# State-space scan pipeline rework: decay factors to SBUF, C rows to PSUM, one scan per step, B product two steps ahead, layer-norm scaling moved to ScalarE

A Trainium2 kernel in Tile, reviewed for correctness before it was run.

## The reference

~~~python
import numpy as np
import jax
import jax.numpy as jnp
def _softmax(x, axis=-1):
    return jax.nn.softmax(x, axis=axis)
def _gelu(x):
    return jax.nn.gelu(x, approximate=True)
def _silu(x):
    return jax.nn.silu(x)
def _sigmoid(x):
    return jax.nn.sigmoid(x)
def _layernorm(x, axis=-1, eps=1e-05):
    m = jnp.mean(x, axis=axis, keepdims=True)
    v = jnp.var(x, axis=axis, keepdims=True)
    return (x - m) / jnp.sqrt(v + eps)
def _scatter_add(tgt, idx, src, axis=0):
    return tgt.at[idx].add(src)
def _segment_sum(src, seg, n):
    return jax.ops.segment_sum(src, seg, n)
kernel_name = 'mk_decoder_preln_d1_seqx_r4_e0db53'
def setup_inputs(seed: int=0):
    np.random.seed(seed)
    _w = jnp.asarray
    def _rec_inputs():
        import jax
        import jax.numpy as jnp
        _rk = jax.random.key(seed)
        x = 7.22e-05 + 1 * jax.random.normal(jax.random.fold_in(_rk, 1), (64, 128, 512), jnp.float32)
        _lenS = 128 - jax.random.randint(jax.random.fold_in(_rk, 7), (64,), 0, max(1, 128 // 4) + 1, jnp.int32)
        _lenS2 = 128 - jax.random.randint(jax.random.fold_in(_rk, 8), (64,), 0, max(1, 128 // 4) + 1, jnp.int32)
        _ctx_2048P = jax.random.normal(jax.random.fold_in(_rk, 11), (64, 16, 512), jnp.float32)
        _ctx_2048c = jax.random.dirichlet(jax.random.fold_in(_rk, 511), 0.3 * jnp.ones((16,), jnp.float32), (64, 128))
        _ctx_2048t = jnp.einsum('bsk,bkd->bsd', _ctx_2048c, _ctx_2048P)
        _ctx_2048t = _ctx_2048t * jax.lax.rsqrt(jnp.mean(jnp.square(_ctx_2048t)) + 1e-12) * 0.953939
        ctx_2048 = 4.13588e-05 + 0.999923 * (_ctx_2048t + 0.3 * jax.random.normal(jax.random.fold_in(_rk, 611), (64, 128, 512), jnp.float32))
        return (x, ctx_2048)
    x, ctx_2048 = _rec_inputs()
    def _L0_attn_setup():
        import jax, jax.numpy as jnp
        import numpy as np
        B, L, H, I, N, R, K = (2, 256, 512, 1024, 16, 128, 4)
        key = jax.random.key(seed)
        ks = jax.random.split(key, 8)
        sc = lambda k, shape, s: jax.random.normal(k, shape, dtype=jnp.float32) * s
        x = jax.random.normal(ks[0], (B, L, H), dtype=jnp.float32)
        in_proj_w = sc(ks[1], (2 * I, H), 0.02)
        conv_w = sc(ks[2], (I, 1, K), 0.2)
        conv_b = jnp.zeros((I,), jnp.float32)
        x_proj_w = sc(ks[3], (R + 2 * N, I), 0.02)
        dt_proj_w = sc(ks[4], (I, R), 0.05)
        dt_proj_b = sc(ks[5], (I,), 0.5) - 2.0
        A_log = jnp.log(jnp.broadcast_to(jnp.arange(1, N + 1, dtype=jnp.float32)[None, :], (I, N)))
        D = jnp.ones((I,), jnp.float32)
        out_proj_w = sc(ks[6], (H, I), 0.02)
        return dict(x=x, in_proj_w=in_proj_w, conv_w=conv_w, conv_b=conv_b, x_proj_w=x_proj_w, dt_proj_w=dt_proj_w, dt_proj_b=dt_proj_b, A_log=A_log, D=D, out_proj_w=out_proj_w)
    _L0_attn_all = _L0_attn_setup()
    _L0_attn_in = {k: v for k, v in _L0_attn_all.items() if k in ('in_proj_w', 'conv_w', 'conv_b', 'x_proj_w', 'dt_proj_w', 'dt_proj_b', 'A_log', 'D', 'out_proj_w')}
    del _L0_attn_all
    def _L0_xattn_setup():
        import jax, jax.numpy as jnp
        import numpy as np
        N, E, T, H = (8, 128, 512, 8)
        key = jax.random.key(seed)
        ks = jax.random.split(key, 6)
        s = 1.0 / np.sqrt(E)
        return {'mask': jax.random.normal(ks[0], (N, E, T), jnp.float32), 'encodings': jax.random.normal(ks[1], (N, E, T), jnp.float32), 'w_in': jax.random.normal(ks[2], (3 * E, E), jnp.float32) * s, 'b_in': jnp.zeros((3 * E,), jnp.float32), 'w_out': jax.random.normal(ks[3], (E, E), jnp.float32) * s, 'b_out': jnp.zeros((E,), jnp.float32), 'w_ct': jax.random.normal(ks[4], (E, E), jnp.float32) * s, 'b_ct': jnp.zeros((E,), jnp.float32), 'local_size': 64}
    _L0_xattn_all = _L0_xattn_setup()
    _L0_xattn_in = {k: v for k, v in _L0_xattn_all.items() if k in ('w_in', 'b_in', 'w_out', 'b_out', 'w_ct', 'b_ct')}
    del _L0_xattn_all
    def _L0_ffn_setup():
        import jax, jax.numpy as jnp
        import numpy as np
        H = 512
        E = 8
        K = 2
        I = 16
        key = jax.random.key(seed)
        k1, k2, k3, k4 = jax.random.split(key, 4)
        B, T = (2, 1024)
        x = jax.random.normal(k1, (B, T, H), dtype=jnp.float32)
        router_w = jax.random.normal(k2, (E, H), dtype=jnp.float32) / np.sqrt(H)
        down_w = jax.random.normal(k3, (E, I, H), dtype=jnp.float32) / np.sqrt(H)
        up_w = jax.random.normal(k4, (E, H, I), dtype=jnp.float32) / np.sqrt(I)
        return {'x': x, 'router_w': router_w, 'down_w': down_w, 'up_w': up_w}
    _L0_ffn_all = _L0_ffn_setup()
    _L0_ffn_in = {k: v for k, v in _L0_ffn_all.items() if k in ('router_w', 'down_w', 'up_w')}
    del _L0_ffn_all
    return {'x': x, 'ctx_2048': ctx_2048, 'L0_attn_in_proj_w': _L0_attn_in['in_proj_w'], 'L0_attn_conv_w': _L0_attn_in['conv_w'], 'L0_attn_conv_b': _L0_attn_in['conv_b'], 'L0_attn_x_proj_w': _L0_attn_in['x_proj_w'], 'L0_attn_dt_proj_w': _L0_attn_in['dt_proj_w'], 'L0_attn_dt_proj_b': _L0_attn_in['dt_proj_b'], 'L0_attn_A_log': _L0_attn_in['A_log'], 'L0_attn_D': _L0_attn_in['D'], 'L0_attn_out_proj_w': _L0_attn_in['out_proj_w'], 'L0_xattn_w_in': _L0_xattn_in['w_in'], 'L0_xattn_b_in': _L0_xattn_in['b_in'], 'L0_xattn_w_out': _L0_xattn_in['w_out'], 'L0_xattn_b_out': _L0_xattn_in['b_out'], 'L0_xattn_w_ct': _L0_xattn_in['w_ct'], 'L0_xattn_b_ct': _L0_xattn_in['b_ct'], 'L0_ffn_router_w': _L0_ffn_in['router_w'], 'L0_ffn_down_w': _L0_ffn_in['down_w'], 'L0_ffn_up_w': _L0_ffn_in['up_w']}
def reference(x, ctx_2048, L0_attn_in_proj_w, L0_attn_conv_w, L0_attn_conv_b, L0_attn_x_proj_w, L0_attn_dt_proj_w, L0_attn_dt_proj_b, L0_attn_A_log, L0_attn_D, L0_attn_out_proj_w, L0_xattn_w_in, L0_xattn_b_in, L0_xattn_w_out, L0_xattn_b_out, L0_xattn_w_ct, L0_xattn_b_ct, L0_ffn_router_w, L0_ffn_down_w, L0_ffn_up_w):
    import jax
    import jax.numpy as jnp
    def _L0_attn_ref(x, in_proj_w, conv_w, conv_b, x_proj_w, dt_proj_w, dt_proj_b, A_log, D, out_proj_w):
        import jax, jax.numpy as jnp
        import numpy as np
        B, L, H, I, N, R, K = (2, 256, 512, 1024, 16, 128, 4)
        nI, nK = (conv_w.shape[0], conv_w.shape[2])
        nR = dt_proj_w.shape[1]
        nN = A_log.shape[1]
        proj = jnp.einsum('blh,ph->blp', x, in_proj_w)
        h_in, gate = jnp.split(proj, 2, axis=-1)
        hc = jnp.transpose(h_in, (0, 2, 1))
        hc = jax.lax.conv_general_dilated(hc, conv_w, (1,), [(nK - 1, 0)], dimension_numbers=('NCH', 'OIH', 'NCH'), feature_group_count=nI)
        u = jax.nn.silu(hc + conv_b[None, :, None])
        uT = jnp.transpose(u, (0, 2, 1))
        ssm = jnp.einsum('bli,pi->blp', uT, x_proj_w)
        ts, Bm, Cm = jnp.split(ssm, [nR, nR + nN], axis=-1)
        dt = jax.nn.softplus(jnp.einsum('blr,ir->bli', ts, dt_proj_w) + dt_proj_b)
        A = -jnp.exp(A_log)
        dA = jnp.exp(dt[..., None] * A[None, None])
        dBx = (dt * uT)[..., None] * Bm[:, :, None, :]
        def combine(c1, c2):
            a1, b1 = c1
            a2, b2 = c2
            return (a2 * a1, a2 * b1 + b2)
        _, hstates = jax.lax.associative_scan(combine, (dA, dBx), axis=1)
        y = jnp.einsum('blin,bln->bli', hstates, Cm) + D * uT
        y = y * jax.nn.silu(gate)
        return jnp.einsum('bli,hi->blh', y, out_proj_w)
    def _L0_xattn_ref(mask, encodings, w_in, b_in, w_out, b_out, w_ct, b_ct, local_size):
        import jax, jax.numpy as jnp
        import numpy as np
        N, E, T, H = (8, 128, 512, 8)
        n, e, t = mask.shape
        d = e // H
        x = jnp.transpose(mask, (0, 2, 1))
        qkv = x @ w_in.T + b_in
        q, k, v = jnp.split(qkv, 3, axis=-1)
        q = q.reshape(n, t, H, d)
        k = k.reshape(n, t, H, d)
        v = v.reshape(n, t, H, d)
        scores = jnp.einsum('bqhd,bkhd->bhqk', q, k) / jnp.sqrt(jnp.asarray(d, q.dtype))
        idx = jnp.arange(t)
        band = jnp.abs(idx[:, None] - idx[None, :]) <= local_size
        neg = jnp.asarray(jnp.finfo(scores.dtype).min, scores.dtype)
        scores = jnp.where(band[None, None], scores, neg)
        attn = jax.nn.softmax(scores, axis=-1)
        o = jnp.einsum('bhqk,bkhd->bqhd', attn, v).reshape(n, t, e)
        o = o @ w_out.T + b_out
        o = jnp.transpose(o, (0, 2, 1))
        y = jax.nn.relu(o) * encodings
        out = jnp.einsum('nit,io->not', y, w_ct) + b_ct[None, :, None]
        return out
    def _L0_ffn_ref(x, router_w, down_w, up_w):
        import jax, jax.numpy as jnp
        import numpy as np
        H = 512
        E = 8
        K = 2
        I = 16
        logits = jnp.einsum('bth,eh->bte', x, router_w)
        weights = jax.nn.softmax(logits, axis=-1)
        top_w, top_idx = jax.lax.top_k(weights, K)
        topk_mask = jnp.sum(jax.nn.one_hot(top_idx, E, dtype=x.dtype), axis=-2)
        gate = weights * topk_mask
        h = jnp.einsum('bth,eih->beti', x, down_w)
        a = jax.nn.silu(h)
        expert_out = jnp.einsum('beti,ehi->beth', a, up_w)
        out = jnp.einsum('beth,bte->bth', expert_out, gate)
        return out
    x = x + _L0_attn_ref(_layernorm(x, axis=-1), L0_attn_in_proj_w, L0_attn_conv_w, L0_attn_conv_b, L0_attn_x_proj_w, L0_attn_dt_proj_w, L0_attn_dt_proj_b, L0_attn_A_log, L0_attn_D, L0_attn_out_proj_w)
    x = x + _L0_xattn_ref(_layernorm(x, axis=-1), ctx_2048, L0_xattn_w_in, L0_xattn_b_in, L0_xattn_w_out, L0_xattn_b_out, L0_xattn_w_ct, L0_xattn_b_ct, 64)
    x = x + _L0_ffn_ref(_layernorm(x, axis=-1), L0_ffn_router_w, L0_ffn_down_w, L0_ffn_up_w)
    return x
_drawn_inputs = setup_inputs
def setup_inputs(seed=0):
    import zlib
    import numpy as np
    out = dict(_drawn_inputs(seed))
    spreads = {'L0_attn_conv_b': (0.0, 0.497),
     'L0_attn_D': (1.0, 0.6),
     'L0_xattn_b_in': (0.0, 0.1),
     'L0_xattn_b_out': (0.0, 0.1),
     'L0_xattn_b_ct': (0.0, 0.1)}
    factors = {'L0_attn_x_proj_w': 8.0,
     'L0_attn_dt_proj_w': 8.0,
     'L0_attn_dt_proj_b': 8.0,
     'L0_attn_A_log': 8.0}
    for name, (base, spread) in spreads.items():
        noise = np.random.default_rng([zlib.crc32(name.encode()), seed]).standard_normal(out[name].shape)
        drawn = base * np.exp(spread * noise) if base else spread * noise
        out[name] = jnp.asarray(drawn.astype(out[name].dtype))
    for name, factor in factors.items():
        out[name] = (out[name] * factor).astype(out[name].dtype)
    return out
~~~

## The kernel before

This version passed the check below.

~~~python
from contextlib import ExitStack
import concourse.bass as bass
import concourse.tile as tile
from concourse import mybir
from concourse.masks import make_identity
from concourse._compat import with_exitstack
F32 = mybir.dt.float32
BF16 = mybir.dt.bfloat16
AF = mybir.ActivationFunctionType
ALU = mybir.AluOpType
AX = mybir.AxisListType
PSUM = bass.MemoryType.PSUM
DRAM = bass.MemoryType.DRAM
P = 128
H = 512
I = 1024
R = 128
NS = 16
KC = 4
HC = H // P
IC = I // P
NH = 8
HD = 16
LOCAL = 64
E = 8
EI = 128
NEG = -1.0e30
EPS = 1e-5
GB = 2
TG = GB * P
NJ = 4
STEPS = IC * NJ
TICKS = 8
EDGE = P + LOCAL
MID = P + 2 * LOCAL
PAIR = EDGE + MID
PAIRS = (
    ((0, 0, 0, EDGE), (1, EDGE, P - LOCAL, 2 * P + LOCAL)),
    ((2, 0, 2 * P - LOCAL, 3 * P + LOCAL), (3, MID, 3 * P - LOCAL, 4 * P)),
)
class Lane:
    def __init__(self, gen):
        self.gen, self.done = gen, False
        self.step()
    def step(self):
        try:
            self.left, self.need = next(self.gen)
        except StopIteration:
            self.done = True
    def tick(self):
        if self.done:
            return
        self.left -= 1
        if self.left <= 0 and (self.need is None or self.need()):
            self.step()
@with_exitstack
def decoder_layer_kernel(
    ctx: ExitStack,
    tc: tile.TileContext,
    x: bass.AP,
    enc: bass.AP,
    w_inproj: bass.AP,
    conv_w: bass.AP,
    conv_b: bass.AP,
    w_xproj: bass.AP,
    w_dt: bass.AP,
    dt_b: bass.AP,
    a_log: bass.AP,
    d_skip: bass.AP,
    w_outproj: bass.AP,
    w_qk: bass.AP,
    b_qk: bass.AP,
    w_v: bass.AP,
    b_v: bass.AP,
    w_o: bass.AP,
    b_o: bass.AP,
    w_ct: bass.AP,
    b_ct: bass.AP,
    w_rd: bass.AP,
    w_up: bass.AP,
    out: bass.AP,
):
    nc = tc.nc
    n_groups = x.shape[0] // GB
    n_steps = n_groups * STEPS
    def pool(name, bufs, **kw):
        return ctx.enter_context(tc.tile_pool(name=name, bufs=bufs, **kw))
    const = pool("const", 1)
    sb = pool("sb", 1)
    ps_d = pool("ps_d", 1, space=PSUM)
    ps_y = pool("ps_y", 1, space=PSUM)
    ps_a = pool("ps_a", 2, space=PSUM)
    ps_b = pool("ps_b", 1, space=PSUM)
    dram = pool("dram", 4, space=DRAM)
    def work(shape, tag, bufs, name):
        return sb.tile(shape, F32, tag=tag, bufs=bufs, name=name)
    def flat(t):
        return t.rearrange("p a b -> p (a b)")
    xin = {}
    def load_x(g):
        t = work([P, GB, H], "xf", 1, f"xf_{g}")
        for b in range(GB):
            nc.sync.dma_start(out=t[:, b, :], in_=x[g * GB + b])
        xin[g] = t
    load_x(0)
    def load(name, src, shape):
        t = const.tile(shape, F32, tag=name, name=name)
        nc.sync.dma_start(out=t, in_=src)
        return t
    cw = load("cw", conv_w.rearrange("(c p) k -> p c k", p=P), [P, IC, KC])
    cb = load("cb", conv_b.rearrange("(c p) -> p c", p=P), [P, IC])
    wi = {}
    def load_wi(c):
        t = work([P, 2, HC, P], "wi" if c < IC else "wg", 1, f"wi_{c}")
        nc.sync.dma_start(out=t, in_=w_inproj[c // 2])
        wi[c] = t
    wos = {}
    def load_wo(c):
        t = work([P, 2, H], "wo", 2, f"wo_{c}")
        nc.sync.dma_start(out=t, in_=w_outproj[c // 2])
        wos[c] = t
    load_wi(0)
    load_wi(IC)
    wx = load("wx", w_xproj.rearrange("(c p) m -> p c m", p=P), [P, IC, R + 2 * NS])
    wdt = load("wdt", w_dt, [R, I])
    dtb = load("dtb", dt_b.rearrange("(c p) -> p c", p=P), [P, IC])
    acol = load("acol", a_log, [P, STEPS * 4])
    dsk = load("dsk", d_skip.rearrange("(c p) -> p c", p=P), [P, IC])
    wqk = load("wqk", w_qk, [P, 2, 2, P])
    bqk = load("bqk", b_qk, [P, 4])
    wv = load("wv", w_v, [P, P])
    bv = load("bv", b_v, [P, 2])
    wao = load("wao", w_o, [P, 2, P])
    bao = load("bao", b_o.unsqueeze(1), [P, 1])
    wct = load("wct", w_ct, [P, P])
    bct = load("bct", b_ct.unsqueeze(1), [P, 1])
    wrd = load("wrd", w_rd.rearrange("(c p) m -> p c m", p=P), [P, HC, E + EI])
    wup = load("wup", w_up, [EI, H])
    load_wo(0)
    load_wo(2)
    def fixed(shape, name, fill=None, dtype=F32):
        t = const.tile(shape, dtype, tag=name, name=name)
        if fill is not None:
            nc.gpsimd.memset(t, fill)
        return t
    ident = fixed([P, P], "ident")
    make_identity(nc, ident)
    ones = fixed([P, 1], "ones", 1.0)
    nhalf = fixed([P, GB], "nhalf", -0.5)
    for t in (cw.rearrange("p c k -> p (c k)"), cb, dsk, wup):
        nc.vector.tensor_scalar(t, t, 0.5, None, ALU.mult)
    nc.scalar.activation(acol, acol, AF.Exp)
    nc.vector.tensor_scalar(acol, acol, -1.0, None, ALU.mult)
    identb = fixed([P, P], "identb", dtype=BF16)
    nc.vector.tensor_copy(identb, ident)
    ddiag = fixed([P, IC, P], "ddiag")
    for c in range(IC):
        nc.vector.tensor_scalar(ddiag[:, c, :], ident, dsk[:, c : c + 1], None, ALU.mult)
    def select(t, op, base, pattern, cm, fill):
        nc.gpsimd.affine_select(
            out=t, in_=t, compare_op=op, fill=fill, base=base, pattern=pattern,
            channel_multiplier=cm,
        )
    sely = fixed([P, 32], "sely", 0.5)
    select(sely, ALU.is_ge, 0, [[-4, 32]], 1, 0.0)
    select(sely, ALU.is_ge, 3, [[4, 32]], -1, 0.0)
    selb = fixed([P, NJ, 32, 4], "selb", 0.0)
    selc = fixed([P, NJ, 32, 4], "selc", 0.0)
    for r in range(4):
        for t, off in ((selb, 0), (selc, NS)):
            for j in range(NJ):
                select(
                    t[:, j], ALU.not_equal, -(32 * r + off + 4 * j), [[0, 32], [-1, 4]], 1, 1.0
                )
    maskf = work([P, 2 * EDGE + MID], "f", 4, "maskf")
    nc.gpsimd.memset(maskf, 0.0)
    for c0, cn, off in ((0, EDGE, 0), (EDGE, MID, LOCAL), (EDGE + MID, EDGE, LOCAL)):
        m = maskf[:, c0 : c0 + cn]
        select(m, ALU.is_ge, LOCAL - off, [[1, cn]], -1, NEG)
        select(m, ALU.is_ge, LOCAL + off, [[-1, cn]], 1, NEG)
    mask = fixed([P, 2 * EDGE + MID], "mask", dtype=BF16)
    nc.vector.tensor_copy(mask, maskf)
    for r in range(4):
        select(bqk[:, 2:4], ALU.not_equal, -(32 * r + HD), [[0, 2]], 1, 1.0)
    pb = ps_b.tile([P, H], F32, tag="b", name="pb")
    for k in range(2):
        nc.tensor.matmul(
            pb[:, 0:1], wao[:, k, :], bv[:, k : k + 1], start=(k == 0), stop=(k == 1)
        )
    nc.vector.tensor_tensor(bao, bao, pb[:, 0:1], ALU.add)
    rank = fixed([P, E], "rank")
    for e in range(E):
        nc.gpsimd.memset(rank[:, e : e + 1], float(E - e))
    da = []
    for h in range(2):
        t = ps_d.tile([P, 2, GB, P], F32, tag=f"da{h}", name=f"da{h}")
        nc.vector.memset(t, 0.0)
        da.append(t)
    va = fixed([P, 4, NH, 32], "va", 0.0)
    nc.gpsimd.memset(va[:, :, :, HD : HD + 1], 1.0)
    u, y, gate, brep, crep, dtd, dud = {}, {}, {}, {}, {}, {}, {}
    dtr, dur, hs, yps = {}, {}, {}, {}
    now = [0]
    def where(k):
        g, m = divmod(k, STEPS)
        return (g, *divmod(m, NJ))
    def loads(k):
        if k >= n_steps:
            return
        g, ib, _ = where(k)
        for lst, d, nm in ((dtr, dtd, "dtr"), (dur, dud, "dur")):
            t = work([P, 4, TG], nm, 2, f"{nm}_{k}")
            src = d[g, ib // 4][ib % 4].rearrange("i c t -> i (c t)")
            nc.sync.dma_start(
                out=flat(t), in_=src.unsqueeze(1).to_broadcast([32, 4, 4 * TG])
            )
            lst[g, ib] = t
    def by_b(k):
        if k < n_steps:
            g, ib, j = where(k)
            hs[k] = work([P, 4, TG], "h", 2, f"h_{k}")
            nc.gpsimd.tensor_tensor(
                hs[k], dur[g, ib], brep[g][:, j, :].unsqueeze(1).to_broadcast([P, 4, TG]),
                ALU.mult,
            )
    def decays(k, half):
        if k >= n_steps:
            return
        g, ib, j = where(k)
        d4 = dtr[g, ib].rearrange("p c (b t) -> p c b t", b=GB)
        for s in range(2):
            c = 2 * half + s
            col = (ib * NJ + j) * 4 + c
            nc.scalar.activation(
                da[half][:, s, :, 1:], d4[:, c, :, 1:], AF.Exp, scale=acol[:, col : col + 1]
            )
    def scan(k, half):
        if k >= n_steps:
            return
        h = flat(hs[k][:, 2 * half : 2 * half + 2, :])
        nc.vector.tensor_tensor_scan(
            h, da[half].rearrange("p c b t -> p (c b t)"), h, 0.0, ALU.mult, ALU.add
        )
    def by_c(k):
        if k >= n_steps:
            return
        g, ib, j = where(k)
        h = work([P, 4, TG], "hc", 2, f"hc_{k}")
        nc.vector.tensor_tensor(
            h, hs.pop(k), crep[g][:, j, :].unsqueeze(1).to_broadcast([P, 4, TG]), ALU.mult
        )
        if j == 0:
            yps[0] = ps_y.tile([P, TG], F32, tag="y", name=f"yp_{g}_{ib}")
            nc.tensor.matmul(
                yps[0], ddiag[:, ib, :], u[g, ib // 2][:, ib % 2, :, :].rearrange("p b t -> p (b t)"),
                start=True, stop=False, skip_group_check=True,
            )
        for c in range(4):
            nc.tensor.matmul(
                yps[0][32 * c : 32 * c + 32, :], sely, h[:, c, :],
                start=False, stop=(j == NJ - 1), skip_group_check=True,
            )
    def gated(k):
        g, ib, j = where(k)
        if j == NJ - 1:
            y[g, ib] = work([P, TG], "y", 10, f"y_{g}_{ib}")
            nc.vector.tensor_tensor(
                y[g, ib], yps[0], gate[g, ib // 2][:, ib % 2, :], ALU.mult
            )
    pending = []
    def later(ticks, gen):
        pending.append([ticks, gen])
    held = {"b": False}
    def free_b():
        return not held["b"]
    def take_b(name):
        assert not held["b"]
        held["b"] = True
        return ps_b.tile([P, H], F32, tag="b", name=name)
    def give_b():
        held["b"] = False
    def at(k):
        return lambda: now[0] >= k
    def moments(src, name):
        mv = work([P, GB, 2], "mv", 3, f"mv_{name}")
        for b in range(GB):
            st = work([P, 6], "st", 4, f"st_{name}_{b}")
            nc.vector.bn_stats(st, src[:, b, :])
            nc.vector.bn_aggr(mv[:, b, :], st)
        return mv
    def inv_std(mv, name):
        rs = work([P, GB], "rs", 3, f"rs_{name}")
        nc.gpsimd.tensor_scalar(rs, mv[:, :, 1], EPS, None, ALU.add)
        nc.gpsimd.tensor_tensor(rs, rs, nhalf, ALU.pow)
        return rs
    def normalise1(dst, src, mv, rs, b):
        nc.vector.tensor_scalar(
            dst, src[:, b, :], mv[:, b, 0:1], rs[:, b : b + 1], ALU.subtract, ALU.mult
        )
    def normalise(dst, src, mv, rs):
        for b in range(GB):
            normalise1(dst[:, b, :], src, mv, rs, b)
    def transposes(pt, src):
        for k in range(HC):
            nc.tensor.transpose(pt[:, k * P : (k + 1) * P], src[:, k * P : (k + 1) * P], ident)
    def in_proj(g, c, name):
        ps = take_b(name)
        w = wi.pop(c)
        for s in range(2):
            for k in range(HC):
                nc.tensor.matmul(
                    ps[:, s * TG : (s + 1) * TG], w[:, s, k, :], flat3(xnT[g][:, k, :, :]),
                    start=(k == 0), stop=(k == HC - 1),
                )
        return ps
    def flat3(t):
        return t.rearrange("p b t -> p (b t)")
    xnT = {}
    def silu(t, name):
        th = work([P, 2 * TG], "f", 4, name)
        nc.scalar.activation(th, t, AF.Tanh)
        yield 4
        nc.gpsimd.tensor_tensor(th, th, t, ALU.mult)
        nc.gpsimd.tensor_tensor(t, t, th, ALU.add)
    def front(g):
        xf = xin.pop(g)
        mv = moments(xf, f"a{g}")
        yield 2, None
        rs = inv_std(mv, f"a{g}")
        yield 3, None
        normalise(xf, xf, mv, rs)
        xnT[g] = work([P, HC, GB, P], "xnT", 2, f"xnT_{g}")
        for b in range(GB):
            yield 2, free_b
            pt = take_b(f"pt_{g}_{b}")
            transposes(pt, xf[:, b, :])
            yield 3, None
            nc.scalar.copy(xnT[g][:, :, b, :], pt.rearrange("p (k t) -> p k t", k=HC))
            give_b()
        for c2 in range(0, IC, 2):
            yield 1, free_b
            ps = in_proj(g, c2, f"pin_{g}_{c2}")
            uc = work([P, 2, GB, P], "u", 7, f"u_{g}_{c2}")
            u[g, c2 // 2] = uc
            yield 6, None
            hin = ps.rearrange("p (c b t) -> p c b t", c=2, b=GB)
            for s in range(2):
                c = c2 + s
                nc.scalar.activation(
                    uc[:, s], hin[:, s], AF.Identity, bias=cb[:, c : c + 1],
                    scale=cw[:, c, KC - 1 : KC],
                )
            for s in range(2):
                c = c2 + s
                yield (3, 1)[s], None
                for d in range(1, KC):
                    nc.vector.scalar_tensor_tensor(
                        uc[:, s, :, d:], hin[:, s, :, : P - d], cw[:, c, KC - 1 - d : KC - d],
                        uc[:, s, :, d:], ALU.mult, ALU.add,
                    )
            give_b()
            if c2 + 2 < IC:
                load_wi(c2 + 2)
            elif g + 1 < n_groups:
                load_x(g + 1)
                load_wi(0)
            later(3, silu(uc.rearrange("p c b t -> p (c b t)"), f"th_{g}_{c2}"))
        yield 8, None
        def uf(c):
            return flat3(u[g, c // 2][:, c % 2, :, :])
        yield 1, free_b
        ps = take_b(f"pbc_{g}")
        for c in range(IC):
            r = 32 * (c % 4)
            nc.tensor.matmul(
                ps[r : r + 32, :TG], wx[:, c, R:], uf(c), start=(c < 4), stop=(c >= 4),
                skip_group_check=True,
            )
        yield 2, None
        bc = work([P, TG], "bc", 1, f"bc_{g}")
        nc.scalar.copy(bc, ps[:, :TG])
        give_b()
        yield 1, free_b
        ps = take_b(f"pts_{g}")
        for c in range(IC):
            nc.tensor.matmul(
                ps[:, :TG], wx[:, c, :R], uf(c), start=(c == 0), stop=(c == IC - 1)
            )
        yield 4, None
        ts = work([R, TG], "ts", 1, f"ts_{g}")
        nc.scalar.copy(ts, ps[:, :TG])
        give_b()
        for sel, lst, nm in ((selb, brep, "brep"), (selc, crep, "crep")):
            lst[g] = work([P, NJ, TG], nm, 2, f"{nm}_{g}")
            for j2 in range(0, NJ, 2):
                yield 1, free_b
                ps = take_b(f"p{nm}_{g}_{j2}")
                for j in (j2, j2 + 1):
                    nc.tensor.matmul(
                        ps[:, (j - j2) * TG : (j - j2 + 1) * TG], sel[:, j].rearrange("p i n -> p (i n)"),
                        bc, start=True, stop=True,
                    )
                yield 3, None
                nc.scalar.copy(flat(lst[g][:, j2 : j2 + 2, :]), ps)
                give_b()
        for half in range(2):
            e = work([P, 4, TG], "f", 4, f"e_{g}_{half}")
            dt = work([P, 4, TG], "f", 4, f"dt_{g}_{half}")
            for s2 in range(0, 4, 2):
                yield 1, free_b
                ps = take_b(f"pz_{g}_{half}_{s2}")
                c2 = 4 * half + s2
                for s in range(2):
                    nc.tensor.matmul(
                        ps[:, s * TG : (s + 1) * TG], wdt[:, (c2 + s) * P : (c2 + s + 1) * P],
                        ts, start=True, stop=True,
                    )
                yield 3, None
                for s in range(2):
                    b = dtb[:, c2 + s : c2 + s + 1]
                    z = ps[:, s * TG : (s + 1) * TG]
                    nc.scalar.activation(e[:, s2 + s, :], z, AF.Abs, bias=b)
                    nc.scalar.activation(dt[:, s2 + s, :], z, AF.Relu, bias=b)
                give_b()
            yield 1, None
            nc.scalar.activation(flat(e), flat(e), AF.Exp, scale=-1.0)
            yield 3, None
            lo = work([P, 4, TG], "f", 4, f"lo_{g}_{half}")
            ln = work([P, 4, TG], "f", 4, f"ln_{g}_{half}")
            nc.scalar.activation(flat(ln), flat(e), AF.Ln, bias=ones)
            nc.vector.tensor_scalar(flat(lo), flat(e), 1.0, -1.0, ALU.add, ALU.add)
            yield 5, None
            nc.gpsimd.tensor_tensor(flat(lo), flat(e), flat(lo), ALU.subtract)
            yield 4, None
            nc.gpsimd.tensor_tensor(flat(lo), flat(lo), flat(ln), ALU.add)
            yield 4, None
            nc.gpsimd.tensor_tensor(flat(dt), flat(dt), flat(lo), ALU.add)
            yield 4, None
            for s in range(2):
                nc.gpsimd.tensor_tensor(
                    flat(e[:, 2 * s : 2 * s + 2, :]), flat(dt[:, 2 * s : 2 * s + 2, :]),
                    u[g, 2 * half + s].rearrange("p c b t -> p (c b t)"), ALU.mult,
                )
            later(8, to_dram(g, half, dt, e))
    def to_dram(g, half, dt, du):
        for src, dst, nm in ((dt, dtd, "dt"), (du, dud, "du")):
            d = dram.tile([4, 32, 4, TG], F32, tag=nm, name=f"{nm}d_{g}_{half}")
            for c in range(4):
                nc.sync.dma_start(out=d[c].rearrange("i g t -> g i t"), in_=src[:, c, :])
            dst[g, half] = d
        yield 1
    def strand_b():
        for g in range(n_groups):
            yield 1, at((g - 1) * STEPS)
            yield from front(g)
    def strand_c():
        for g in range(n_groups):
            for q in range(IC // 2):
                k0 = g * STEPS + q * 2 * NJ - 6
                yield 1, lambda: now[0] >= k0 and g in xnT and ready(g)
                yield 1, free_b
                ps = in_proj(g, IC + 2 * q, f"pg_{g}_{q}")
                yield 7, None
                load_wi(IC + (2 * q + 2) % IC)
                gt = work([P, 2, TG], "gt", 2, f"gt_{g}_{q}")
                nc.scalar.activation(flat(gt), ps, AF.Tanh, scale=0.5)
                yield 3, None
                nc.vector.scalar_tensor_tensor(flat(gt), flat(gt), 1.0, ps, ALU.add, ALU.mult)
                give_b()
                gate[g, q] = gt
    def ready(g):
        return (g, IC // 2 - 1) in u
    xr, body, oT, sums, tails, past = {}, {}, {}, {}, {}, set()
    def out_proj(g):
        t = work([P, GB, H], "xr", 2, f"xr_{g}")
        for b in range(GB):
            nc.sync.dma_start(out=t[:, b, :], in_=x[g * GB + b])
        xr[g] = t
        po = ps_a.tile([P, GB, H], F32, tag="a", name=f"po_{g}")
        for c2 in range(0, IC, 2):
            w = wos.pop(c2)
            for c in (c2, c2 + 1):
                for b in range(GB):
                    nc.tensor.matmul(
                        po[:, b, :], y[g, c][:, b * P : (b + 1) * P], w[:, c - c2, :],
                        start=(c == 0), stop=(c == IC - 1),
                    )
            yield 5, None
            load_wo((c2 + 4) % IC)
        yield 3, None
        nc.vector.tensor_tensor(flat(t), flat(po), flat(t), ALU.add)
        yield 1, None
        mv = moments(t, f"b{g}")
        yield 3, None
        rs = inv_std(mv, f"b{g}")
        yield 4, None
        body[g] = work([P, GB, H], "body", 1, f"body_{g}")
        normalise(body[g], t, mv, rs)
        yield 2, None
    def scores(left, right, rows, s, i, name):
        ps = [
            ps_a.tile([P, 2, H], F32, tag="a", name=f"{name}_{s}_{i}_{rp}") for rp in range(2)
        ]
        for r in range(4):
            nc.tensor.matmul(
                ps[r // 2][:, r % 2, :PAIR], identb, mask[:, i * EDGE : i * EDGE + PAIR],
                start=True, stop=False,
            )
        for blk, c0, r0, r1 in PAIRS[i]:
            for r in range(4):
                nc.tensor.matmul(
                    ps[r // 2][:, r % 2, c0 : c0 + r1 - r0],
                    left[32 * r : 32 * r + rows, s, blk * P : (blk + 1) * P],
                    right[32 * r : 32 * r + rows, s, r0:r1],
                    start=False, stop=(c0 > 0),
                )
        return ps
    def attend(g, b):
        n = f"{g}_{b}"
        xl = body[g][:, b, :]
        qT = work([P, 2, H], "qT", 1, f"qT_{n}")
        kT = work([P, 2, H], "kT", 1, f"kT_{n}")
        pqk = []
        for a in range(2):
            t = ps_a.tile([P, 2, H], F32, tag="a", name=f"pqk_{n}_{a}")
            for s in range(2):
                nc.tensor.matmul(t[:, s, :], wqk[:, a, s, :], xl, start=True, stop=True)
            pqk.append(t)
        for a, dst in enumerate((qT, kT)):
            yield (4, 2)[a], None
            for s in range(2):
                nc.scalar.activation(
                    dst[:, s, :], pqk[a][:, s, :], AF.Identity,
                    bias=bqk[:, 2 * a + s : 2 * a + s + 1],
                )
        pv = ps_a.tile([P, 2, H], F32, tag="a", name=f"pv_{n}")
        for k in range(4):
            nc.tensor.matmul(
                pv[:, 0, k * P : (k + 1) * P], xl[:, k * P : (k + 1) * P], wv,
                start=True, stop=True,
            )
        yield 3, None
        nc.scalar.copy(
            va[:, :, :, 0:HD], pv[:, 0, :].rearrange("p (k h d) -> p k h d", k=4, h=NH)
        )
        mx = work([P, 4, NH], "mx", 2, f"mx_{n}")
        for s in range(2):
            for i in range(2):
                yield 1, None
                ps = scores(qT, kT, HD, s, i, f"sq_{n}")
                for rp in range(2):
                    yield (6, 1)[rp], None
                    for blk, c0, r0, r1 in PAIRS[i]:
                        h0 = 4 * s + 2 * rp
                        nc.vector.tensor_reduce(
                            mx[:, blk, h0 : h0 + 2], ps[rp][:, :, c0 : c0 + r1 - r0],
                            AX.X, ALU.max,
                        )
        yield 2, None
        pm = ps_a.tile([P, 2, H], F32, tag="a", name=f"pm_{n}")
        for k in range(4):
            nc.tensor.matmul(
                pm[:NH, 0, k * P : (k + 1) * P], mx[:, k, :], ident, start=True, stop=True
            )
        yield 2, None
        nm = work([NH, H], "nm", 1, f"nm_{n}")
        nc.scalar.activation(nm, pm[:NH, 0, :], AF.Copy, scale=-1.0)
        yield 3, None
        for s in range(2):
            nc.sync.dma_start(out=qT[HD::32, s, :], in_=nm[4 * s : 4 * s + 4, :])
        yield 5, None
        oT[g, b] = work([P, 2, H], "oT", 1, f"oT_{n}")
        sd = dram.tile([2, 4, H], F32, tag="sd", name=f"sd_{n}")
        for s in range(2):
            pe = {}
            for i in range(2):
                ps = scores(kT, qT, 32, s, i, f"sk_{n}")
                for rp in range(2):
                    yield (6, 1)[rp], None
                    t = work([P, 2, PAIR], "pe", 4, f"pe_{n}_{s}_{i}_{rp}")
                    nc.scalar.activation(t, ps[rp][:, :, :PAIR], AF.Exp, scale=0.25)
                    pe[i, rp] = t
                yield 1, None
            if s == 0:
                yield 1, lambda: (g, b) == (0, 0) or ((g, b - 1) if b else (g - 1, GB - 1)) in tails
            po = ps_a.tile([P, 2, H], F32, tag="a", name=f"po_{n}_{s}")
            for i in range(2):
                for blk, c0, r0, r1 in PAIRS[i]:
                    for r in range(4):
                        nc.tensor.matmul(
                            po[32 * r : 32 * r + 32, 0, r0:r1],
                            va[:, blk, 4 * s + r, :],
                            pe[i, r // 2][:, r % 2, c0 : c0 + r1 - r0],
                            start=(blk == 0), stop=(blk == 3), skip_group_check=True,
                        )
            yield 3, None
            nc.scalar.copy(oT[g, b][:, s, :], po[:, 0, :])
        yield 3, None
        for s in range(2):
            nc.sync.dma_start(out=sd[s], in_=oT[g, b][HD::32, s, :])
        sums[g, b] = sd
        past.add((g, b))
    def tail(g, b):
        n = f"{g}_{b}"
        o = oT.pop((g, b))
        en = work([P, H], "en", 1, f"en_{n}")
        nc.sync.dma_start(out=en, in_=enc[g * GB + b])
        sm = work([P, 32], "sm", 2, f"sm_{n}")
        nc.sync.dma_start(out=sm, in_=sums.pop((g, b)).rearrange("s r (c t) -> (s r c) t", t=32))
        yield 9, None
        nc.vector.reciprocal(sm, sm)
        yield 3, None
        rd = dram.tile([2, 4, H], F32, tag="rd", name=f"rd_{n}")
        nc.sync.dma_start(out=rd.rearrange("s r (c t) -> (s r c) t", t=32), in_=sm)
        yield 6, None
        rc = work([P, 2, H], "rc", 1, f"rc_{n}")
        for r in range(4):
            nc.sync.dma_start(
                out=rc[32 * r : 32 * r + 32], in_=rd[:, r, :].partition_broadcast(32)
            )
        yield 9, None
        nc.gpsimd.tensor_tensor(flat(o), flat(o), flat(rc), ALU.mult)
        yield 6, free_b
        pw = take_b(f"pw_{n}")
        for s in range(2):
            nc.tensor.matmul(pw, wao[:, s, :], o[:, s, :], start=(s == 0), stop=(s == 1))
        yield 6, None
        y2 = work([P, H], "y2", 1, f"y2_{n}")
        nc.scalar.activation(y2, pw, AF.Relu, bias=bao)
        give_b()
        yield 4, None
        nc.vector.tensor_tensor(y2, y2, en, ALU.mult)
        yield 2, free_b
        pc = take_b(f"pc_{n}")
        nc.tensor.matmul(pc, wct, y2, start=True, stop=True)
        yield 4, None
        xb = xr[g][:, b, :]
        nc.vector.scalar_tensor_tensor(xb, pc, bct, xb, ALU.add, ALU.add)
        give_b()
        tails[g, b] = True
    def experts(g):
        t = xr[g]
        mv = moments(t, f"c{g}")
        yield 2, None
        rs = inv_std(mv, f"c{g}")
        yield 3, None
        plv = work([P, GB, E + EI], "plv", 1, f"plv_{g}")
        for b in range(GB):
            xn = work([P, H], "en", 1, f"xn_{g}_{b}")
            normalise1(xn, t, mv, rs, b)
            yield 2, free_b
            pt = take_b(f"ptc_{g}_{b}")
            transposes(pt, xn)
            yield 3, None
            xfT = work([P, H], "y2", 1, f"xfT_{g}_{b}")
            nc.scalar.copy(xfT, pt)
            give_b()
            yield 2, free_b
            pl = take_b(f"pl_{g}_{b}")
            for k in range(HC):
                nc.tensor.matmul(
                    pl[:, : E + EI], xfT[:, k * P : (k + 1) * P], wrd[:, k, :],
                    start=(k == 0), stop=(k == HC - 1),
                )
            yield 3, None
            nc.scalar.copy(plv[:, b, :], pl[:, : E + EI])
            give_b()
        yield 2, None
        def small(nm, last=E):
            shape = [P, GB, last] if last else [P, GB]
            return work(shape, f"r{nm}", 1, f"r{nm}_{g}")
        def wide(t):
            return t.unsqueeze(2).to_broadcast([P, GB, E])
        mx, sm = small("mx", 0), small("sm", 0)
        wt = small("wt")
        nc.vector.tensor_reduce(mx, plv[:, :, :E], AX.X, ALU.max)
        nc.vector.tensor_tensor(wt, plv[:, :, :E], wide(mx), ALU.subtract)
        yield 1, None
        nc.scalar.activation(wt, wt, AF.Exp)
        ac = work([P, GB, EI], "ac", 1, f"ac_{g}")
        nc.scalar.activation(ac, plv[:, :, E:], AF.Tanh, scale=0.5)
        yield 2, None
        nc.vector.scalar_tensor_tensor(ac, ac, 1.0, plv[:, :, E:], ALU.add, ALU.mult)
        nc.vector.tensor_reduce(sm, wt, AX.X, ALU.add)
        nc.vector.reciprocal(sm, sm)
        nc.vector.tensor_tensor(wt, wt, wide(sm), ALU.mult)
        rest, one, two = small("rest"), small("one"), small("two")
        def first_largest(dst, src):
            nc.vector.tensor_reduce(mx, src, AX.X, ALU.max)
            nc.vector.tensor_tensor(dst, src, wide(mx), ALU.is_equal)
            nc.vector.tensor_tensor(
                dst, dst, rank.unsqueeze(1).to_broadcast([P, GB, E]), ALU.mult
            )
            nc.vector.tensor_reduce(mx, dst, AX.X, ALU.max)
            nc.vector.tensor_tensor(dst, dst, wide(mx), ALU.is_equal)
        first_largest(one, wt)
        yield 1, None
        nc.vector.scalar_tensor_tensor(rest, one, -2.0, wt, ALU.mult, ALU.add)
        first_largest(two, rest)
        nc.vector.tensor_tensor(one, one, two, ALU.add)
        nc.vector.tensor_tensor(wt, wt, one, ALU.mult)
        a4 = ac.rearrange("p b (e i) -> p b e i", e=E)
        nc.vector.tensor_tensor(
            a4, a4, wt.unsqueeze(3).to_broadcast([P, GB, E, EI // E]), ALU.mult
        )
        yield 1, None
        yield 1, free_b
        pa = take_b(f"pa_{g}")
        for b in range(GB):
            nc.tensor.transpose(pa[:, b * P : (b + 1) * P], ac[:, b, :], ident)
        yield 2, None
        aT = work([P, TG], "aT", 1, f"aT_{g}")
        nc.scalar.copy(aT, pa[:, :TG])
        give_b()
        for b in range(GB):
            yield 2, free_b
            pu = take_b(f"pu_{g}_{b}")
            nc.tensor.matmul(pu, aT[:, b * P : (b + 1) * P], wup, start=True, stop=True)
            yield 5, None
            nc.vector.tensor_tensor(t[:, b, :], pu, t[:, b, :], ALU.add)
            give_b()
        yield 3, None
        for b in range(GB):
            nc.sync.dma_start(out=out[g * GB + b], in_=t[:, b, :])
    def strand_a():
        for g in range(n_groups):
            yield 1, lambda: (g, IC - 1) in y
            yield from out_proj(g)
            for b in range(GB):
                yield 1, None
                yield from attend(g, b)
    def strand_t():
        for g in range(n_groups):
            for b in range(GB):
                yield 4, lambda: (g, b) in past
                yield from tail(g, b)
            yield 2, None
            yield from experts(g)
    with tc.manual_schedule():
        lanes = [Lane(s()) for s in (strand_c, strand_t, strand_a, strand_b)]
        c_, t_, a_, b_ = lanes
        def tick(n=1):
            for _ in range(n):
                for p in list(pending):
                    p[0] -= 1
                    if p[0] <= 0:
                        p[0] = next(p[1], None)
                        if p[0] is None:
                            pending.remove(p)
                for ln in lanes:
                    ln.tick()
        now[0] = -STEPS
        while (0, 1) not in dtd:
            tick()
        now[0] = -3
        loads(0)
        loads(NJ)
        tick(2)
        by_b(0)
        for h in range(2):
            decays(0, h)
        for k in range(n_steps + 1):
            now[0] = k
            if k % NJ == 0 and k:
                loads(k + NJ)
            by_b(k + 1)
            scan(k, 0)
            decays(k + 1, 0)
            tick(2)
            scan(k, 1)
            decays(k + 1, 1)
            if k:
                gated(k - 1)
            tick(2)
            by_c(k)
            tick(TICKS - 4)
        late = 0
        while pending or not all(ln.done for ln in lanes):
            now[0] += 1
            tick()
            late += 1
            assert late < 10000
def _laid_out(i):
    import numpy as np
    w_in, b_in = i["L0_xattn_w_in"], i["L0_xattn_b_in"]
    w_qk = np.zeros((P, 2, 2, 4, 32), w_in.dtype)
    w_qk[..., :HD] = w_in[: 2 * P].T.reshape(P, 2, 2, 4, HD)
    b_qk = np.zeros((4, 32, 2, 2), b_in.dtype)
    b_qk[:, :HD] = b_in[: 2 * P].reshape(2, 2, 4, HD).transpose(2, 3, 0, 1)
    w_o = np.zeros((4, 32, 2, P), w_in.dtype)
    w_o[:, :HD] = i["L0_xattn_w_out"].T.reshape(2, 4, HD, P).transpose(1, 2, 0, 3)
    b_v = np.zeros((4, 32, 2), b_in.dtype)
    b_v[:, :HD] = b_in[2 * P :].reshape(2, 4, HD).transpose(1, 2, 0)
    down = i["L0_ffn_down_w"].reshape(EI, H)
    return {
        "x": i["x"],
        "enc": i["ctx_2048"],
        "w_inproj": i["L0_attn_in_proj_w"].reshape(IC, 2, P, HC, P).transpose(0, 4, 1, 3, 2),
        "conv_w": i["L0_attn_conv_w"].reshape(I, KC),
        "conv_b": i["L0_attn_conv_b"],
        "w_xproj": i["L0_attn_x_proj_w"].T,
        "w_dt": i["L0_attn_dt_proj_w"].T,
        "dt_b": i["L0_attn_dt_proj_b"],
        "a_log": i["L0_attn_A_log"].reshape(IC, 4, 32, NJ, 4).transpose(2, 4, 0, 3, 1).reshape(P, P),
        "d_skip": i["L0_attn_D"],
        "w_outproj": i["L0_attn_out_proj_w"].T.reshape(IC // 2, 2, P, H).transpose(0, 2, 1, 3),
        "w_qk": w_qk.reshape(P, 2, 2, P),
        "b_qk": b_qk.reshape(P, 4),
        "w_v": w_in[2 * P :].T,
        "b_v": b_v.reshape(P, 2),
        "w_o": w_o.reshape(P, 2, P),
        "b_o": i["L0_xattn_b_out"],
        "w_ct": i["L0_xattn_w_ct"],
        "b_ct": i["L0_xattn_b_ct"],
        "w_rd": np.concatenate([i["L0_ffn_router_w"].T, down.T], axis=1),
        "w_up": i["L0_ffn_up_w"].transpose(0, 2, 1).reshape(EI, H),
    }
def kernel(**inputs):
    import numpy as np
    import concourse.bacc as bacc
    from concourse.bass_utils import run_bass_kernel_spmd
    nc = bacc.Bacc("TRN2", target_bir_lowering=False, num_devices=1)
    arrays, args = {}, []
    for name, a in _laid_out({k: np.asarray(v) for k, v in inputs.items()}).items():
        a = np.ascontiguousarray(a)
        arrays[f"in_{name}"] = a
        args.append(
            nc.dram_tensor(f"in_{name}", a.shape, mybir.dt.from_np(a.dtype), kind="ExternalInput").ap()
        )
    shape = inputs["x"].shape
    args.append(nc.dram_tensor("out_0", shape, F32, kind="ExternalOutput").ap())
    with tile.TileContext(nc) as tc:
        decoder_layer_kernel(tc, *args)
    r = run_bass_kernel_spmd(nc, [arrays], core_ids=[0])
    return r.results[0]["out_0"]
~~~

## The change

The change shortens the VectorE critical path of the selective scan. The decay factors move from PSUM into two alternating SBUF tiles, so one 1024-element `tensor_tensor_scan` covers a whole step. The two freed PSUM banks hold the replicated C rows. The B product runs two steps ahead, and B rows are replicated in half-group tiles just in time. The output matmuls trail by one step. Layer-norm scaling becomes a ScalarE `Identity` with per-partition scale and bias, and the attention ReLU works in place in PSUM.

~~~diff
--- before.py
+++ after.py
@@ -86,9 +86,9 @@
     def pool(name, bufs, **kw):
         return ctx.enter_context(tc.tile_pool(name=name, bufs=bufs, **kw))
     const = pool("const", 1)
     sb = pool("sb", 1)
-    ps_d = pool("ps_d", 1, space=PSUM)
+    ps_c = pool("ps_c", 1, space=PSUM)
     ps_y = pool("ps_y", 1, space=PSUM)
     ps_a = pool("ps_a", 2, space=PSUM)
     ps_b = pool("ps_b", 1, space=PSUM)
     dram = pool("dram", 4, space=DRAM)
@@ -190,17 +190,15 @@
     nc.vector.tensor_tensor(bao, bao, pb[:, 0:1], ALU.add)
     rank = fixed([P, E], "rank")
     for e in range(E):
         nc.gpsimd.memset(rank[:, e : e + 1], float(E - e))
-    da = []
-    for h in range(2):
-        t = ps_d.tile([P, 2, GB, P], F32, tag=f"da{h}", name=f"da{h}")
-        nc.vector.memset(t, 0.0)
-        da.append(t)
+    da = [fixed([P, 4, GB, P], f"da{i}") for i in range(2)]
+    for i in range(2):
+        nc.vector.memset(da[i], 0.0)
     va = fixed([P, 4, NH, 32], "va", 0.0)
     nc.gpsimd.memset(va[:, :, :, HD : HD + 1], 1.0)
     u, y, gate, brep, crep, dtd, dud = {}, {}, {}, {}, {}, {}, {}
-    dtr, dur, hs, yps = {}, {}, {}, {}
+    dtr, dur, hs, hcs, yps, bcs = {}, {}, {}, {}, {}, {}
     now = [0]
     def where(k):
         g, m = divmod(k, STEPS)
         return (g, *divmod(m, NJ))
@@ -217,39 +215,41 @@
             lst[g, ib] = t
     def by_b(k):
         if k < n_steps:
             g, ib, j = where(k)
-            hs[k] = work([P, 4, TG], "h", 2, f"h_{k}")
+            hs[k] = work([P, 4, TG], "h", 3, f"h_{k}")
             nc.gpsimd.tensor_tensor(
-                hs[k], dur[g, ib], brep[g][:, j, :].unsqueeze(1).to_broadcast([P, 4, TG]),
-                ALU.mult,
-            )
-    def decays(k, half):
+                hs[k], dur[g, ib],
+                brep[g, j // 2][:, j % 2, :].unsqueeze(1).to_broadcast([P, 4, TG]), ALU.mult,
+            )
+    def decays(k):
         if k >= n_steps:
             return
         g, ib, j = where(k)
         d4 = dtr[g, ib].rearrange("p c (b t) -> p c b t", b=GB)
-        for s in range(2):
-            c = 2 * half + s
+        for c in range(4):
             col = (ib * NJ + j) * 4 + c
             nc.scalar.activation(
-                da[half][:, s, :, 1:], d4[:, c, :, 1:], AF.Exp, scale=acol[:, col : col + 1]
-            )
-    def scan(k, half):
-        if k >= n_steps:
-            return
-        h = flat(hs[k][:, 2 * half : 2 * half + 2, :])
-        nc.vector.tensor_tensor_scan(
-            h, da[half].rearrange("p c b t -> p (c b t)"), h, 0.0, ALU.mult, ALU.add
-        )
+                da[k % 2][:, c, :, 1:], d4[:, c, :, 1:], AF.Exp, scale=acol[:, col : col + 1]
+            )
+    def scan(k):
+        if k < n_steps:
+            nc.vector.tensor_tensor_scan(
+                flat(hs[k]), da[k % 2].rearrange("p c b t -> p (c b t)"), flat(hs[k]), 0.0,
+                ALU.mult, ALU.add,
+            )
     def by_c(k):
         if k >= n_steps:
             return
         g, ib, j = where(k)
-        h = work([P, 4, TG], "hc", 2, f"hc_{k}")
+        hcs[k] = work([P, 4, TG], "hc", 2, f"hc_{k}")
         nc.vector.tensor_tensor(
-            h, hs.pop(k), crep[g][:, j, :].unsqueeze(1).to_broadcast([P, 4, TG]), ALU.mult
+            hcs[k], hs.pop(k),
+            crep[g, j // 2][:, j % 2, :].unsqueeze(1).to_broadcast([P, 4, TG]), ALU.mult,
         )
+    def summed(k):
+        g, ib, j = where(k)
+        h = hcs.pop(k)
         if j == 0:
             yps[0] = ps_y.tile([P, TG], F32, tag="y", name=f"yp_{g}_{ib}")
             nc.tensor.matmul(
                 yps[0], ddiag[:, ib, :], u[g, ib // 2][:, ib % 2, :, :].rearrange("p b t -> p (b t)"),
@@ -262,9 +262,9 @@
             )
     def gated(k):
         g, ib, j = where(k)
         if j == NJ - 1:
-            y[g, ib] = work([P, TG], "y", 10, f"y_{g}_{ib}")
+            y[g, ib] = work([P, TG], "y", 9, f"y_{g}_{ib}")
             nc.vector.tensor_tensor(
                 y[g, ib], yps[0], gate[g, ib // 2][:, ib % 2, :], ALU.mult
             )
     pending = []
@@ -288,19 +288,20 @@
             nc.vector.bn_stats(st, src[:, b, :])
             nc.vector.bn_aggr(mv[:, b, :], st)
         return mv
     def inv_std(mv, name):
-        rs = work([P, GB], "rs", 3, f"rs_{name}")
-        nc.gpsimd.tensor_scalar(rs, mv[:, :, 1], EPS, None, ALU.add)
-        nc.gpsimd.tensor_tensor(rs, rs, nhalf, ALU.pow)
+        rs = work([P, 2, GB], "rs", 3, f"rs_{name}")
+        nc.gpsimd.tensor_scalar(rs[:, 0, :], mv[:, :, 1], EPS, None, ALU.add)
+        nc.gpsimd.tensor_tensor(rs[:, 0, :], rs[:, 0, :], nhalf, ALU.pow)
         return rs
-    def normalise1(dst, src, mv, rs, b):
-        nc.vector.tensor_scalar(
-            dst, src[:, b, :], mv[:, b, 0:1], rs[:, b : b + 1], ALU.subtract, ALU.mult
+    def shift(mv, rs):
+        nc.vector.scalar_tensor_tensor(
+            rs[:, 1, :], mv[:, :, 0], -1.0, rs[:, 0, :], ALU.mult, ALU.mult
         )
-    def normalise(dst, src, mv, rs):
-        for b in range(GB):
-            normalise1(dst[:, b, :], src, mv, rs, b)
+    def normalise(dst, src, rs, b):
+        nc.scalar.activation(
+            dst, src[:, b, :], AF.Identity, bias=rs[:, 1, b : b + 1], scale=rs[:, 0, b : b + 1]
+        )
     def transposes(pt, src):
         for k in range(HC):
             nc.tensor.transpose(pt[:, k * P : (k + 1) * P], src[:, k * P : (k + 1) * P], ident)
     def in_proj(g, c, name):
@@ -326,10 +327,13 @@
         xf = xin.pop(g)
         mv = moments(xf, f"a{g}")
         yield 2, None
         rs = inv_std(mv, f"a{g}")
-        yield 3, None
-        normalise(xf, xf, mv, rs)
+        yield 8, None
+        shift(mv, rs)
+        yield 2, None
+        for b in range(GB):
+            normalise(xf[:, b, :], xf, rs, b)
         xnT[g] = work([P, HC, GB, P], "xnT", 2, f"xnT_{g}")
         for b in range(GB):
             yield 2, free_b
             pt = take_b(f"pt_{g}_{b}")
@@ -389,21 +393,9 @@
         yield 4, None
         ts = work([R, TG], "ts", 1, f"ts_{g}")
         nc.scalar.copy(ts, ps[:, :TG])
         give_b()
-        for sel, lst, nm in ((selb, brep, "brep"), (selc, crep, "crep")):
-            lst[g] = work([P, NJ, TG], nm, 2, f"{nm}_{g}")
-            for j2 in range(0, NJ, 2):
-                yield 1, free_b
-                ps = take_b(f"p{nm}_{g}_{j2}")
-                for j in (j2, j2 + 1):
-                    nc.tensor.matmul(
-                        ps[:, (j - j2) * TG : (j - j2 + 1) * TG], sel[:, j].rearrange("p i n -> p (i n)"),
-                        bc, start=True, stop=True,
-                    )
-                yield 3, None
-                nc.scalar.copy(flat(lst[g][:, j2 : j2 + 2, :]), ps)
-                give_b()
+        bcs[g] = bc
         for half in range(2):
             e = work([P, 4, TG], "f", 4, f"e_{g}_{half}")
             dt = work([P, 4, TG], "f", 4, f"dt_{g}_{half}")
             for s2 in range(0, 4, 2):
@@ -441,8 +433,26 @@
                     flat(e[:, 2 * s : 2 * s + 2, :]), flat(dt[:, 2 * s : 2 * s + 2, :]),
                     u[g, 2 * half + s].rearrange("p c b t -> p (c b t)"), ALU.mult,
                 )
             later(8, to_dram(g, half, dt, e))
+        for jp in range(NJ // 2):
+            yield 1, lambda: free_b() and now[0] >= (g - 1) * STEPS + (STEPS - 3) * jp
+            brep[g, jp] = work([P, 2, TG], "brep", 3, f"brep_{g}_{jp}")
+            ps = take_b(f"pbrep_{g}_{jp}")
+            rows(ps.rearrange("p (j t) -> p j t", j=2), selb, g, jp)
+            yield 4, None
+            nc.scalar.copy(flat(brep[g, jp]), ps)
+            give_b()
+    def rows(dst, sel, g, jp):
+        for j in range(2):
+            nc.tensor.matmul(
+                dst[:, j, :], sel[:, 2 * jp + j].rearrange("p i n -> p (i n)"), bcs[g],
+                start=True, stop=True,
+            )
+    def c_rows(g, jp):
+        if g < n_groups:
+            crep[g, jp] = ps_c.tile([P, 2, TG], F32, tag=f"c{jp}", name=f"crep_{g}_{jp}")
+            rows(crep[g, jp], selc, g, jp)
     def to_dram(g, half, dt, du):
         for src, dst, nm in ((dt, dtd, "dt"), (du, dud, "du")):
             d = dram.tile([4, 32, 4, TG], F32, tag=nm, name=f"{nm}d_{g}_{half}")
             for c in range(4):
@@ -450,9 +460,9 @@
             dst[g, half] = d
         yield 1
     def strand_b():
         for g in range(n_groups):
-            yield 1, at((g - 1) * STEPS)
+            yield 1, at((g - 1) * STEPS - 3)
             yield from front(g)
     def strand_c():
         for g in range(n_groups):
             for q in range(IC // 2):
@@ -492,11 +502,14 @@
         yield 1, None
         mv = moments(t, f"b{g}")
         yield 3, None
         rs = inv_std(mv, f"b{g}")
-        yield 4, None
+        yield 6, None
+        shift(mv, rs)
+        yield 2, None
         body[g] = work([P, GB, H], "body", 1, f"body_{g}")
-        normalise(body[g], t, mv, rs)
+        for b in range(GB):
+            normalise(body[g][:, b, :], t, rs, b)
         yield 2, None
     def scores(left, right, rows, s, i, name):
         ps = [
             ps_a.tile([P, 2, H], F32, tag="a", name=f"{name}_{s}_{i}_{rp}") for rp in range(2)
@@ -624,13 +637,13 @@
         pw = take_b(f"pw_{n}")
         for s in range(2):
             nc.tensor.matmul(pw, wao[:, s, :], o[:, s, :], start=(s == 0), stop=(s == 1))
         yield 6, None
+        nc.scalar.activation(pw, pw, AF.Relu, bias=bao)
+        yield 4, None
         y2 = work([P, H], "y2", 1, f"y2_{n}")
-        nc.scalar.activation(y2, pw, AF.Relu, bias=bao)
+        nc.vector.tensor_tensor(y2, pw, en, ALU.mult)
         give_b()
-        yield 4, None
-        nc.vector.tensor_tensor(y2, y2, en, ALU.mult)
         yield 2, free_b
         pc = take_b(f"pc_{n}")
         nc.tensor.matmul(pc, wct, y2, start=True, stop=True)
         yield 4, None
@@ -642,13 +655,15 @@
         t = xr[g]
         mv = moments(t, f"c{g}")
         yield 2, None
         rs = inv_std(mv, f"c{g}")
-        yield 3, None
+        yield 8, None
+        shift(mv, rs)
+        yield 2, None
         plv = work([P, GB, E + EI], "plv", 1, f"plv_{g}")
         for b in range(GB):
             xn = work([P, H], "en", 1, f"xn_{g}_{b}")
-            normalise1(xn, t, mv, rs, b)
+            normalise(xn, t, rs, b)
             yield 2, free_b
             pt = take_b(f"ptc_{g}_{b}")
             transposes(pt, xn)
             yield 3, None
@@ -754,25 +769,32 @@
             tick()
         now[0] = -3
         loads(0)
         loads(NJ)
-        tick(2)
+        while (0, 1) not in brep:
+            tick()
         by_b(0)
-        for h in range(2):
-            decays(0, h)
+        by_b(1)
+        decays(0)
+        for jp in range(NJ // 2):
+            c_rows(0, jp)
         for k in range(n_steps + 1):
             now[0] = k
-            if k % NJ == 0 and k:
-                loads(k + NJ)
-            by_b(k + 1)
-            scan(k, 0)
-            decays(k + 1, 0)
+            if k % NJ == 2:
+                loads(k + 6)
+            by_b(k + 2)
+            scan(k)
+            decays(k + 1)
             tick(2)
-            scan(k, 1)
-            decays(k + 1, 1)
+            if k:
+                summed(k - 1)
+            if k % STEPS == STEPS - 1:
+                c_rows(k // STEPS + 1, 0)
+            if k % STEPS == 1 and k > STEPS:
+                c_rows(k // STEPS, 1)
+            tick(2)
             if k:
                 gated(k - 1)
-            tick(2)
             by_c(k)
             tick(TICKS - 4)
         late = 0
         while pending or not all(ln.done for ln in lanes):
~~~

## The check

The check is the build for the chip, then a run in the instruction-level simulator with its race detector on. The run must end, and the outputs must be finite and agree with the reference within bounds. The ways it can end:

A. it passes
B. a data race: two accesses to the same memory (SBUF, PSUM or DRAM) that nothing orders, a PSUM bank conflict among them
C. a semaphore race: a wait that different increments can meet, or an increment or clear that is not ordered with a wait and can change what the wait sees
D. deadlock or hang: instructions wait on each other for ever, whether the build finds the cycle, the simulator stops, or the run times out
E. NaN or inf turns up in an output or on the way
F. wrong values: finite, but they differ from the reference by more than the check allows
G. a read of memory that was never written or still holds another tile's data, or an access out of bounds
H. the build refuses the kernel: no space, an operand or instruction that the hardware rules do not allow, or a check of the builder such as low-precision accumulation
I. the chip stops the program with an error

## The review, before the run

**Start-up order of `brep` (least trusted).** `by_b(k)` reads `brep[g, j // 2]`. The only writer is `nc.scalar.copy(flat(brep[g, jp]), ps)` in `front`. That copy comes after `yield 4, None`, while the dictionary entry is made before it, at `brep[g, jp] = work(...)`. A key in `brep` therefore means only that the matmuls were emitted.

Trace of group 0:
- During `while (0, 1) not in dtd`, `now` is -32. The `jp = 0` condition is `now >= -32`, so that tile is taken 1 tick and copied 5 ticks after the last dt·u product. This is before `to_dram` fires at 8 ticks.
- The `jp = 1` condition is `now >= -32 + 29 = -3`, so lane b parks there.
- `now[0] = -3`, then `while (0, 1) not in brep: tick()`. On the first tick lane c only advances to its `free_b` yield. Lane b then creates `brep[0, 1]`, takes the bank and emits the matmuls. The loop exits with the copy still 4 ticks away.
- `by_b(0)` and `by_b(1)` use `brep[0, 0]`, which is written. `decays(0)` and `c_rows` run without ticks.
- At `k = 0`, `by_b(k + 2)` runs before any tick. Step 2 has j = 2, so it reads `brep[0, 1][:, 0, :]`. The copy is emitted only in the second `tick(2)` of that step.

The GpSimd multiply therefore precedes the tile's first write in trace order. Tile can order the later copy only as write-after-read. The slot has no earlier owner, so its bytes were never written. If the build does not object, `h_2` is NaN and carries into the output.

Later groups are safe. `brep[g+1, 1]` is taken from step 32g+29 and first read at step 32g+32, about 24 ticks against 5 plus any wait for the bank. Its slot's last reader, `by_b(32g+29)`, is emitted at step 32g+27.

**`dtr` reuse.** `loads(k + 6)` at `k % 4 == 2` takes the slot of the tile that `decays(k + 1)` still reads later in the same step. The sync DMA must wait for that ScalarE work. Nothing on ScalarE up to that point needs a later sync DMA, so there is no cycle if releases count all accessors. `dur` is clean, since its last `by_b` was one step earlier.

**PSUM banks.** `c0` and `c1` are one bank each, `y` 1, `a` 4, `b` 1: 8 in total. `crep[g+1, 0]` is written at step 32g+31, after its last reader `by_c(32g+29)`. `crep[g+1, 1]` is written at step 32g+33 and first read by `by_c(32g+34)`. Two `start=True` groups in one bank use disjoint columns and neither is resumed. `by_c` has only one PSUM input.

**`bc`, one slot.** Its last reader is `c_rows(g, 1)` at step 32g+1. The next write is about 77 ticks into the following front, near step 32g+7.

**Other buffers.** `h` with three slots and `hc` with two each get their next write after the old reader. `da[k % 2]` alternates, and its zeroed first columns reset each segment. Nine `y` slots suffice: `out_proj` starts right after step 32(g+1), and the first reused slot is needed 8 steps later. Lane a takes about 230 of 256 ticks.

**SBUF.** About 41,152 B of constants plus 171,200 B of work tiles is 212,352 B. The Trainium skill's SBUF page puts usable space near 208 KiB (212,992 B), so it fits narrowly.

**Numerics.** `shift` forms -mean·rstd and `Identity` gives x·rstd - mean·rstd, which is correct. The in-place fp32 ReLU in PSUM is legal, and bank b is held until VectorE has read it.

Chances: A 0.03, B 0.01, C 0.01, D 0.09, E 0.13, F 0.02, G 0.64, H 0.06, I 0.01.

Forecast: G

## The result

The version read memory that it had not written, or went out of bounds.

~~~text
RuntimeError: Attempt to read data for sbuf tensor brep_0_1_538 (id: 75) accessed memory that's uninitialized
~~~

## The repair

A later version passed the same check. Against the failing version:

~~~diff
--- before.py
+++ after.py
@@ -436,12 +436,13 @@
             later(8, to_dram(g, half, dt, e))
         for jp in range(NJ // 2):
             yield 1, lambda: free_b() and now[0] >= (g - 1) * STEPS + (STEPS - 3) * jp
-            brep[g, jp] = work([P, 2, TG], "brep", 3, f"brep_{g}_{jp}")
+            t = work([P, 2, TG], "brep", 3, f"brep_{g}_{jp}")
             ps = take_b(f"pbrep_{g}_{jp}")
             rows(ps.rearrange("p (j t) -> p j t", j=2), selb, g, jp)
             yield 4, None
-            nc.scalar.copy(flat(brep[g, jp]), ps)
+            nc.scalar.copy(flat(t), ps)
             give_b()
+            brep[g, jp] = t
     def rows(dst, sel, g, jp):
         for j in range(2):
             nc.tensor.matmul(
~~~

## Which parts matter

Each of these was run through the same check:

- only the part of the repair at lines 443 to 445 (from `nc.scalar.copy(flat(brep[g, jp]), ps)`) of the failing version: was refused by the build ("ValueError: Input dims and shape must have the same length. input_dims = [["p"], ["a"], ["b"]], input_shape = [128, 4, 32, 4] /   line 47, in step: self.left, self.need = next(self.gen) /   line 466, in strand_b: yield from front(g)")

## Why

**The fault.** In `front`, the dictionary entry for a tile of B rows is made well before the tile is written. The line `brep[g, jp] = work([P, 2, TG], "brep", 3, f"brep_{g}_{jp}")` sets the key, then come the matmuls into PSUM and `yield 4, None`. Only then does `nc.scalar.copy(flat(brep[g, jp]), ps)` write the tile. The start-up code takes the key as proof that the data exists: `while (0, 1) not in brep:`.

**Order of events.** Let T be the tick in which lane b calls `later(8, to_dram(...))` for group 0, half 1.
- `brep[0, 0]` is created at T+1 and copied at T+5.
- At T+6 lane b parks, because the condition for `jp = 1` is `now[0] >= -32 + 29`, that is -3, and `now` is -32.
- `dtd` gains the key `(0, 1)` at T+8, and `now[0] = -3` follows.
- At T+9, the first tick of the new loop, lane b sets the key `(0, 1)`, takes the bank and emits the matmuls. The loop ends there. The copy is due four ticks later, at T+13.
- `by_b(0)` and `by_b(1)` read `brep[0, 0]`, which is written.
- At k = 0, `by_b(k + 2)` comes before any tick. Step 2 has j = 2, so it reads `brep[0, 1][:, 0, :]`.
- Two calls of `tick(2)` later the copy is emitted, within the same k.

The read thus precedes the first write in code order. The message names `brep_0_1` as uninitialized, which fits. Its text does not name the reading instruction, but `by_b` is the only reader of `brep`, and `by_b(3)` already comes after the copy.

The version before did not have this fault. There both replications stood ahead of the `dt` loop, so their copies were emitted before `(0, 1)` could appear in `dtd`. The change moved the B rows behind that loop and held back their second half; the C rows went to `c_rows`.

**The repair.** The tile is kept in a local name `t`, and `brep[g, jp] = t` comes after the copy. The wait loop now runs until T+13, so the copy precedes `by_b(2)` in the code and is a real producer for it. This cures the fault: the reader waits for the write, and no dummy fill has been added. A reader that came too early would now meet a missing key while the kernel is built.

The working part is the late `brep[g, jp] = t`. The lines `t = work(...)` and `flat(t)` only make it possible. `give_b()` is unchanged. `rows`, `c_rows`, the loads and the scan have nothing to do with the fault.

**The run of a part.** With only lines 443 to 445, the build refused the kernel. In that variant `front` assigns no `t`, so Python finds the enclosing function's `t`, last bound by `for t, off in ((selb, 0), (selc, NS)):`. That is `selc`, of shape [128, 4, 32, 4], exactly the shape in the error, and `flat` takes three dimensions. The run shows that these lines need `t = work(...)`. It says nothing about the uninitialized read. `t = work(...)` without the other lines was not run; from the code, `flat(brep[g, jp])` would find no key.

## On a chip

It would do harm: the GpSimd multiply for step 2 of group 0 would take whatever bytes lay in that SBUF slot, so states 8 to 11 of the first 128 channels in the first two batch entries would be wrong, with nothing in the code to notice it. This rests on the order of the lines in the code; no chip run is shown.

## The review in hindsight

The review was right in letter and cause. The deciding step was to separate the key from the data: "A key in `brep` therefore means only that the matmuls were emitted." It then counted ticks from the `now >= -3` gate to the copy, and placed `by_b(2)` ahead of them. The tool named the same tile, `brep_0_1`.

One sentence is loose. "If the build does not object, `h_2` is NaN and carries into the output" describes a run that goes on with NaN, which would be letter E. The simulator stopped at the read itself, as the forecast of G requires.

The doubts about slots, banks, SBUF space and a wait cycle in `loads` did not come true: the repaired version keeps all of those lines and passed the same check.

## What to carry to other kernels

When generators or lanes emit instructions in steps, a dictionary key taken as the only proof that a tile's data exists must not be set in an earlier step than the one that emits the instruction which writes the tile. When a producer is moved later or a consumer earlier, recount the ticks for the first trip on its own: here the start-up loop was where the lead was lost. When a repair brings in a new local name, check that the same function assigns it before its use: with only a part of this repair, the name was found in the enclosing function and meant another tile, without a name error.
